# A change to a kernel

A Trainium2 kernel in raw Bass. Each change is traced through the code before it is run; then its result is given, and at the end why.

## The inputs

From the reference program:

~~~python
kernel_name = 'mk_adaln_ffn_d1_seqx_r2_4e7306'
~~~

The reference program's inputs, by name, type and shape:

~~~text
x: float32 [16, 512, 1024]
cond_1024: float32 [16, 512]
L0_cond_W3: float32 [512, 1024]
L0_cond_b3: float32 [1024]
L0_cond_W2: float32 [1024, 1024]
L0_cond_b2: float32 [1024]
L0_ffn_W_base: float32 [1024, 1024]
L0_ffn_b_base: float32 [1024]
L0_ffn_A_s: float32 [1024, 16]
L0_ffn_B_s: float32 [16, 1024]
L0_ffn_A_r: float32 [6, 1024, 16]
L0_ffn_B_r: float32 [6, 16, 1024]
L0_ffn_W_router: float32 [1024, 6]
L0_ffn_b_router: float32 [6]
~~~

## The kernel

This version passes the check below. Parts that the changes do not touch are left out, as marked.

~~~python
from contextlib import ExitStack
import concourse.bass as bass
from concourse import mybir
F32 = mybir.dt.float32
F32R = mybir.dt.float32r
ALU = mybir.AluOpType
ACT = mybir.ActivationFunctionType
AX = mybir.AxisListType
P = 128
NPROD = 7
H = 4
G11, G22, G12, G21 = range(4)
ONTO = (2, 3, 4, 6)
BATCH_OF = {G11: 0, G21: 0, G12: 1, G22: 1}
HALF_OF = {G11: 0, G21: 1, G12: 0, G22: 1}
C11, C12, C22, C21 = range(4)
GB, GA = range(2)
Q11, Q12, Q21, Q22 = range(4)
def adaln_ffn(nc, xT, condT, w3, w2, b2, wbase, bbase, acat, bcat, brouter, outT, E, R):
    NB, K, _, T = xT.shape
    NP = NB // 2
    D = K * P
    QK = w3.shape[1]
    AC = P
    assert E + (E + 1) * R <= AC
    TT = T // P
    HALF = K // 2
    OPS = NPROD * H
    LAST = NP - 1
    ALL = 2 * NP
    y_dram = nc.dram_tensor("y_scratch", (NB, K, P, T), F32, kind="Internal").ap()
    hw_dram = nc.dram_tensor("hw_scratch", (NB, AC, T), F32, kind="Internal").ap()
    logits_dram = nc.dram_tensor("logits_scratch", (NB, E, T), F32, kind="Internal").ap()
    gates_dram = nc.dram_tensor("gates_scratch", (NB, E, T), F32, kind="Internal").ap()
    with ExitStack() as ctx:
        def sb(name, shape, dt=F32, stack=ctx):
            return stack.enter_context(nc.sbuf_tensor(name, shape, dt))
        def sem(name):
            return ctx.enter_context(nc.semaphore(name))
# ... lines 40 to 96 left out
        earlier = sb("earlier", [P, E, E], F32, stage1)
# ... lines 98 to 108 left out
        stage2 = ExitStack()
        sb("pad5", [P, D], F32, stage2)
        low_raw = sb("low_raw", [AC, D], F32, stage2)
        sb("pad6", [P, T], F32, stage2)
        ha_raw = sb("ha_raw", [AC, T], F32, stage2)
        hb_raw = sb("hb_raw", [AC, T], F32, stage2)
        stage2.close()
        low_hi = sb("low_hi", [AC, D], F32R)
        low_lo = sb("low_lo", [AC, D], F32R)
        ha_hi = sb("ha_hi", [AC, T], F32R)
        ha_lo = sb("ha_lo", [AC, T], F32R)
        hb_lo = sb("hb_lo", [AC, T], F32R)
        hb_hi = sb("hb_hi", [AC, T], F32R)
        hd = sb("hd", [AC, T])
        ps = ctx.enter_context(nc.psum_tensor("ps", [P, 8, T], F32))
        Z_BANK = 4
        H_BANK = {GA: 6, GB: 7}
        Q_BANK, QT_BANK, WARM_BANK = 4, 6, 0
        q_tok = [ps[:, QT_BANK + h, 0:HALF * NB].rearrange("p (m b) -> p m b", b=NB) for h in range(2)]
        warm_set = sem("warm_set")
        cond_loaded = sem("cond_loaded")
        bias_loaded = sem("bias_loaded")
        w3_loaded = [sem(f"w3_loaded{n}") for n in range(2 * QK)]
        w2_loaded = [sem(f"w2_loaded{n}") for n in range(3 * H)]
        q_sum = sem("q_sum")
        q_copied = sem("q_copied")
        q_turned = sem("q_turned")
        q_biased = sem("q_biased")
        q_ready = sem("q_ready")
        first_hi_done = sem("first_hi_done")
        w2_hi_done = sem("w2_hi_done")
        s4_hi_done = sem("s4_hi_done")
        s3_hi_done = sem("s3_hi_done")
        a22_hi_done = sem("a22_hi_done")
        w2_lo_done = sem("w2_lo_done")
        s2_hi_done = sem("s2_hi_done")
        s1_hi_done = sem("s1_hi_done")
        s1_made = sem("s1_made")
        s2_made = sem("s2_made")
        s4_made = sem("s4_made")
        s3_made = sem("s3_made")
        const_step = sem("const_step")
        grow_set = sem("grow_set")
        x_loaded = [sem(f"x_loaded{t}") for t in range(4 * H)]
        first_sum = sem("first_sum")
        first_mean = sem("first_mean")
        first_x1 = sem("first_x1")
        x_scaled = {q: sem(f"x_scaled{q}") for q in (G11, G22, G21)}
        shift_made = [sem(f"shift_made{q}") for q in ("a1", "b2", "t1", "a2")]
        shift2_made = sem("shift2_made")
        t1_made = sem("t1_made")
        t2_made = sem("t2_made")
        t3_made = sem("t3_made")
        t4_made = sem("t4_made")
        hi_done = sem("hi_done")
        lo_done = sem("lo_done")
        op_used = sem("op_used")
        bank_done = sem("bank_done")
        p0_copied = sem("p0_copied")
        u2_copied = sem("u2_copied")
        u4_copied = sem("u4_copied")
        c11_done = sem("c11_done")
        relu_done = sem("relu_done")
        c12_done = sem("c12_done")
        c22_done = sem("c22_done")
        c21_done = sem("c21_done")
        buf1_stored = [sem(f"buf1_stored{j}") for j in range(H)]
        buf2_stored = [sem(f"buf2_stored{j}") for j in range(H)]
        buf3_stored = [sem(f"buf3_stored{j}") for j in range(H)]
        a_loaded = sem("a_loaded")
        a_hi_made = sem("a_hi_made")
        a_made = sem("a_made")
        yhi_done = sem("yhi_done")
        ylo_done = sem("ylo_done")
        y_used = sem("y_used")
        h_copied = sem("h_copied")
        logits_stored = sem("logits_stored")
        logits_loaded = sem("logits_loaded")
        gate_step = sem("gate_step")
        shift_ready = sem("shift_ready")
        exp_done = sem("exp_done")
        gates_ready = sem("gates_ready")
        gates_stored = sem("gates_stored")
        grow_loaded = sem("grow_loaded")
        hw_ready = sem("hw_ready")
        hw_stored = [sem("hwb_stored"), sem("hwa_stored")]
        wl_loaded = [sem(f"wl_loaded{n}") for n in range(NPROD)]
        wh_loaded = [sem(f"wh_loaded{n}") for n in range(NPROD)]
        wb_s1 = sem("wb_s1")
        wb_s2 = sem("wb_s2")
        wb_s4 = sem("wb_s4")
        wb_s3 = sem("wb_s3")
        wb_hi_done = sem("wb_hi_done")
        wb_lo_done = sem("wb_lo_done")
        low_loaded = sem("low_loaded")
        low_hi_done = sem("low_hi_done")
        low_done = sem("low_done")
        ha_loaded = sem("ha_loaded")
        hb_loaded = sem("hb_loaded")
        hd_loaded = sem("hd_loaded")
        hd_made = sem("hd_made")
        lr_hi_done = sem("lr_hi_done")
        lr_lo_done = sem("lr_lo_done")
        lr_done = sem("lr_done")
        c11_low = sem("c11_low")
        c11_out = sem("c11_out")
        x12_loaded = [sem(f"x12_loaded{j}") for j in range(H)]
        x22_added = sem("x22_added")
        x21_added = sem("x21_added")
        last_half_stored = sem("last_half_stored")
        def slot(g, n, k):
            return H * ((g + n) % 2) + k
        def op_no(g, n, k):
            return OPS * g + H * n + k + 1
        def used_no(g, n, k):
            return (H - 1) * (NPROD * g + n) + k + 1
        def group_no(g, n, j):
            return OPS * g + H * n + j + 1
        def four(g, j):
            return H * g + j + 1
        def scaled_no(i, q, k):
            return H * (i - (q == G11)) + k + 1
        def y_no(i, c, j):
            return 4 * H * i + H * c + j + 1
        def gate_no(i, w):
            return 2 * i + w + 1
        def loads(g, q, n=0):
            if g < NP:
                return 16 * (g + 1)
            return 16 * (NP + {G11: 1, G21: 1, G12: 3, G22: 2}[q] * (g - NP) + n + 1)
        tile = lambda q, k: H * q + k
        STEPS = 10
        WB_ORDER = (0, 1, 3, 2, 4, 5, 6)
        wb_no = lambda n, k: H * WB_ORDER.index(n) + k + 1
        block = ctx.enter_context(nc.Block())
        @block.sync
        def _(sp):
            def load_x(i, q, k):
                sp.dma_start(src[:, tile(q, k), :], xT[2 * i + BATCH_OF[q], H * HALF_OF[q] + k]
                             ).then_inc(x_loaded[tile(q, k)], 16)
            def load_y(p, q, k):
                if q == G11:
                    sp.wait_ge(buf1_stored[k], 16 * (2 * p + 1))
                elif q == G12:
                    sp.wait_ge(buf1_stored[k], 16 * (2 * p + 2))
                elif q == G22:
                    sp.wait_ge(buf3_stored[k], 16 * (p + 1))
                else:
                    sp.wait_ge(buf2_stored[k], 16 * (p + 1))
                sp.dma_start(src[:, tile(q, k), :], y_dram[2 * p + BATCH_OF[q], H * HALF_OF[q] + k]
                             ).then_inc(x_loaded[tile(q, k)], 16)
            def load_next(i, q, k):
                if i < LAST:
                    load_x(i + 1, q, k)
                else:
                    load_y(0, q, k)
            def load_w3(h, k):
                sp.dma_start(w3_raw[:, h, k], w3[h, k]).then_inc(w3_loaded[h * QK + k], 16)
            def load_w2(q, raw, k):
                sp.dma_start(raw[:, k, :], w2[q // 2, H * (q % 2) + k]).then_inc(w2_loaded[H * min(q, Q21) + k], 16)
            def load_quadrant(out, q, done):
                first = K * (q // 2) + H * (q % 2)
                sp.dma_start(out, wbase[first:first + H].rearrange("k p w -> p k w")).then_inc(done, 16)
            def store_logits(i, w):
                sp.wait_ge(h_copied, gate_no(i, w))
                sp.dma_start(logits_dram[2 * i + (w == GB)], h_sb[w][0:E, :]).then_inc(logits_stored, 16)
            def load_logits(i, w):
                n = gate_no(i, w)
                sp.wait_ge(logits_stored, 16 * n)
                if n > 1:
                    sp.wait_ge(exp_done, n - 1)
                sp.dma_start(logits[:], logits_dram[2 * i + (w == GB)].rearrange("e (p t) -> p e t", t=TT)
                             ).then_inc(logits_loaded, 16)
            def store_gates(i, w):
                sp.wait_ge(gates_ready, gate_no(i, w))
                sp.dma_start(gates_dram[2 * i + (w == GB)].rearrange("e (p t) -> p e t", t=TT), wtok[:]
                             ).then_inc(gates_stored, 16)
            def load_grow(i, w):
                n = gate_no(i, w)
                sp.wait_ge(gates_stored, 16 * n)
                if n > 1:
                    sp.wait_ge(hw_ready, n - 1)
                else:
                    sp.wait_ge(grow_set, 2)
                for e in range(E):
                    sp.dma_start(grow[E + e * R:E + (e + 1) * R, :],
                                 gates_dram[2 * i + (w == GB), e].partition_broadcast(R)).then_inc(grow_loaded, 16)
            def store_hw(i, w):
                sp.wait_ge(hw_ready, gate_no(i, w))
                sp.dma_start(hw_dram[2 * i + (w == GB)], h_sb[w][:]).then_inc(hw_stored[w], 16)
            load_w3(0, 0)
            load_w3(0, 2)
            load_w3(1, 0)
            load_x(0, G11, 0)
            load_w3(1, 2)
            for k in range(1, H):
                load_x(0, G11, k)
                load_w2(Q11, r11, k)
            for k in range(H):
                load_x(0, G21, k)
                load_w2(Q12, r12, k)
            for k in range(H):
                load_x(0, G12, k)
            for k in range(H):
                load_x(0, G22, k)
            for k in range(H):
                load_w2(Q21, r21, k)
                load_w2(Q22, r22, k)
            sp.dma_start(b2_sb[:], b2).then_inc(bias_loaded, 16)
            sp.dma_start(bb_sb[:], bbase).then_inc(bias_loaded, 16)
            sp.dma_start(br_sb[:], brouter.partition_broadcast(P)).then_inc(bias_loaded, 16)
            sp.dma_start(a_raw[:], acat).then_inc(a_loaded, 16)
            def store_c11(i, j):
                sp.wait_ge(relu_done, four(i, j))
                sp.dma_start(y_dram[2 * i, j], buf1[:, j, :]).then_inc(buf1_stored[j], 16)
            def pair(i):
# ... lines 325 to 328 left out
                if last:
                    sp.wait_ge(bank_done, group_no(i, 0, H - 1))
                    load_quadrant(wl_raw[:, 0], Q11, wl_loaded[0])
                for j in range(H if i > 0 else 2):
# ... lines 333 to 347 left out
                if last:
                    sp.wait_ge(bank_done, group_no(i, 2, H - 1))
                    load_quadrant(wl_raw[:, 2], Q21, wl_loaded[2])
                    load_quadrant(wh_raw[:, 2], Q22, wh_loaded[2])
# ... lines 352 to 360 left out
                for k in range(H):
                    sp.wait_ge(lo_done, op_no(i, 5, k))
                    load_next(i, G11, k)
                    if k == 0 and i > 0:
                        load_grow(i - 1, GA)
                    if k > 0:
# ... lines 367 to 374 left out
                for k in range(H):
                    sp.wait_ge(lo_done, op_no(i, 6, k))
                    load_next(i, G21, k)
                    if k == 0 and i > 0:
                        store_hw(i - 1, GA)
                    if k > 0:
# ... lines 381 to 388 left out
                if last:
                    sp.wait_ge(bank_done, group_no(i, 5, H - 1))
                    load_quadrant(wl_raw[:, 5], Q11, wl_loaded[5])
                    load_quadrant(wh_raw[:, 5], Q21, wh_loaded[5])
# ... lines 393 to 397 left out
            def load_ha(p):
                if p == 0:
                    sp.wait_ge(y_used, y_no(LAST, C21, H - 1))
                else:
                    sp.wait_ge(bank_done, group_no(NP + p - 1, 6, H - 1))
                sp.wait_ge(hw_stored[GA], 16 * (p + 1))
                sp.dma_start(ha_raw[:], hw_dram[2 * p]).then_inc(ha_loaded, 16)
            def load_hb(p):
                if p > 0:
                    sp.wait_ge(bank_done, group_no(NP + p - 1, 5, H - 1))
                    sp.wait_ge(hw_stored[GB], 16 * (p + 1))
                else:
                    sp.wait_ge(hw_stored[GB], 16 * NP)
                sp.dma_start(hb_raw[:], hw_dram[2 * p + 1]).then_inc(hb_loaded, 16)
            def load_hd(p):
                if p > 0:
                    sp.wait_ge(lr_lo_done, 3 * p)
                else:
                    sp.wait_ge(c21_done, four(LAST, H - 1))
                sp.dma_start(hd[:], hw_dram[2 * p]).then_inc(hd_loaded, 16)
            def pair2(p):
# ... lines 419 to 434 left out
                for k in range(H):
                    sp.wait_ge(lo_done, op_no(g, 3, k))
                    sp.dma_start(src[:, tile(G12, k), :], xT[2 * p, k]).then_inc(x_loaded[tile(G12, k)], 16)
                    if k == 1 and p == 0:
                        store_gates(LAST, GB)
                if p == 0:
# ... lines 441 to 492 left out
        def _(pool):
# ... lines 494 to 503 left out
            def shift_of(i, q, ks=range(H)):
                for k in ks:
                    if q == G12:
                        pool.wait_ge(t1_made, four(i, k))
                    else:
                        pool.wait_ge(x_scaled[q], scaled_no(i, q, k))
                at = slice(H * q + ks[0], H * q + ks[0] + len(ks))
                nc.gpsimd.tensor_scalar(shift[:, at], vsum[:, at], 1.0 / T, None,
                                        ALU.mult).then_inc(shift_made[q], len(ks))
            def shift2_of(i, ks=range(H)):
                k = ks[-1]
                pool.wait_ge(shift_made[G22], four(i, k))
                pool.wait_ge(shift_made[G12], four(i, k))
                nc.gpsimd.tensor_tensor(shift2[:, ks[0]:k + 1], shift[:, H * G22 + ks[0]:H * G22 + k + 1],
                                        shift[:, H * G12 + ks[0]:H * G12 + k + 1], ALU.subtract
                                        ).then_inc(shift2_made, len(ks))
            def w2_high(n, raw, k):
                nc.gpsimd.tensor_copy(w_hi[:, n, k, :], raw[:, k, :]).then_inc(w2_hi_done, 1)
# ... lines 522 to 538 left out
        def _(act):
            def x_scale(i, q, k):
                t = tile(q, k)
                act.wait_ge(x_loaded[t], 16 * (i + 1))
                if i == 0:
                    act.wait_ge(q_ready, 1 + HALF_OF[q])
                nc.scalar.activation(src[:, t, :], src[:, t, :], ACT.Identity,
                                     scale=qn[:, H * HALF_OF[q] + k, 2 * i + BATCH_OF[q]:2 * i + BATCH_OF[q] + 1],
                                     accum_out=vsum[:, t:t + 1]).then_inc(x_scaled[q], 1)
            def free(g, n, k):
                if k < H - 1:
                    act.wait_ge(op_used, used_no(g, n, k) - 2 * (H - 1))
                else:
                    act.wait_ge(bank_done, group_no(g, n, H - 1) - 2 * H)
            def high(g, n, k, first=False):
                func, source, shifted = ACT.Copy, src, False
                if n == 2:
                    source, t = buf3, k
# ... lines 557 to 565 left out
                elif g < NP:
                    act.wait_ge(shift_made[q], four(g - (n == 0), k))
                    shifted = True
                elif n == 3:
                    act.wait_ge(t1_made, four(g, k))
                else:
                    act.wait_ge(x_loaded[t], loads(g, q))
                    func = ACT.Copy if n == 0 else ACT.Relu
                if not first:
                    free(g, n, k)
                if shifted:
# ... lines 577 to 598 left out
            def copy_p0(g, j):
                act.wait_ge(bank_done, group_no(g, 0, j))
                if g > 0:
                    act.wait_ge(buf1_stored[j], 16 * 2 * g)
                if 0 < g <= NP:
                    act.wait_ge(y_used, y_no(g - 1, C12, j))
                nc.scalar.activation(buf1[:, j, :], ps[:, j, :], ACT.Copy).then_inc(p0_copied, 1)
            def copy_u2(g, j):
                act.wait_ge(bank_done, group_no(g, 2, j))
                if g > 0:
                    act.wait_ge(buf2_stored[j], 16 * g)
                if 0 < g <= NP:
                    act.wait_ge(y_used, y_no(g - 1, C21, j))
                nc.scalar.activation(buf2[:, j, :], ps[:, j, :], ACT.Copy).then_inc(u2_copied, 1)
            def copy_u4(g, j):
                act.wait_ge(bank_done, group_no(g, 3, j))
                if g == 0:
                    nc.scalar.activation(src[:, tile(G12, j), :], ps[:, j, :], ACT.Copy).then_inc(u4_copied, 1)
                    return
                act.wait_ge(t4_made, four(g, j))
                act.wait_ge(t3_made, four(g, j))
                act.wait_ge(lo_done, op_no(g, 2, j))
                nc.scalar.activation(buf3[:, j, :], ps[:, j, :], ACT.Copy).then_inc(u4_copied, 1)
            def relu(i, j):
                act.wait_ge(c11_done, four(i, j))
                nc.scalar.activation(buf1[:, j, :], buf1[:, j, :], ACT.Relu).then_inc(relu_done, 1)
            def c12(i, j):
                act.wait_ge(bank_done, group_no(i, 4, j))
                act.wait_ge(buf1_stored[j], 16 * (2 * i + 1))
                act.wait_ge(y_used, y_no(i, C11, j))
                nc.scalar.activation(buf1[:, j, :], ps[:, j, :], ACT.Relu, bias=b2_sb[:, j:j + 1]
                                     ).then_inc(c12_done, 1)
            def copy_h(i, w):
                act.wait_ge(y_used, y_no(i, C22 if w == GB else C21, H - 1))
                if i > 0:
                    act.wait_ge(hw_stored[w], 16 * i)
                nc.scalar.activation(h_sb[w][:], ps[0:AC, H_BANK[w], :], ACT.Copy).then_inc(h_copied, 1)
            def exponent(i, w):
                act.wait_ge(shift_ready, gate_no(i, w))
                nc.scalar.activation(ex[:], logits[:], ACT.Exp).then_inc(exp_done, 1)
            def first_hi(k):
                act.wait_ge(first_x1, k + 1)
                act.wait_ge(first_mean, k + 1)
                nc.scalar.activation(act_hi[:, slot(0, 0, k), :], src[:, tile(G11, k), :], ACT.Identity,
                                     bias=shift[:, tile(G11, k):tile(G11, k) + 1]).then_inc(hi_done, 1)
            def first_w2(k):
                act.wait_ge(w2_loaded[H * Q11 + k], 16)
                nc.scalar.activation(w_hi[:, 0, k, :], r11[:, k, :], ACT.Copy).then_inc(first_hi_done, 1)
            def first_total(k):
                t = tile(G11, k)
                act.wait_ge(x_loaded[t], 16)
                nc.scalar.activation(act_lo[:, slot(0, 1, k), :], src[:, t, :], ACT.Copy,
                                     accum_out=vsum[:, t:t + 1]).then_inc(first_sum, 1)
# ... lines 652 to 662 left out
            act.wait_ge(q_sum, 2)
            nc.scalar.activation(qrow[:, D // 2:D], ps[0:NB, Q_BANK + 1, :], ACT.Copy).then_inc(q_copied, 1)
            first_total(2)
            first_hi(1)
# ... lines 667 to 672 left out
            for k in range(1, H):
                x_scale(0, G21, k)
                high(0, 1, k - 1, True)
            high(0, 1, H - 1, True)
            for k in range(H):
                x_scale(0, G22, k)
            for j in range(H):
                copy_p0(0, j)
            def sum_high(n, raw, k):
                act.wait_ge(s2_made if n == 2 else s1_made, k + 1)
                nc.scalar.activation(w_hi[:, n, k, :], raw[:, k, :], ACT.Copy
                                     ).then_inc(s2_hi_done if n == 2 else s1_hi_done, 1)
# ... lines 685 to 693 left out
            def wb_high(n, k):
                if n == 3:
                    act.wait_ge(bank_done, group_no(LAST, 3, H - 1))
                    act.wait_ge(wb_s1, k + 1)
                elif n == 2:
# ... lines 699 to 707 left out
            def s3_high(k):
                act.wait_ge(s3_made, k + 1)
                nc.scalar.activation(w_hi[:, 5, k, :], r21[:, k, :], ACT.Copy).then_inc(s3_hi_done, 1)
            def pair(i):
# ... lines 712 to 773 left out
                else:
# ... lines 775 to 801 left out
                    for j in range(H):
# ... lines 803 to 805 left out
                        if j in (1, 2):
                            y_high(i, C11, j + 1)
                        if not last:
                            x_scale(i + 1, G22, j)
                    y_high(i, C12, 0)
                    c12(i, H - 1)
                    y_high(i, C12, 1)
                    for j in range(H):
                        high(i, 6, j)
                        if j >= 2:
                            y_high(i, C12, j)
                        if not last:
                            x_scale(i + 1, G11, j)
                        else:
                            wb_high(3, j)
                    y_high(i, C22, 0)
                    for j in range(H):
                        high(i + 1, 0, j)
                        if j > 0:
                            y_high(i, C22, j)
                        if not last:
                            x_scale(i + 1, G21, j)
                        else:
# ... lines 829 to 831 left out
            def lr_high_a(p):
                act.wait_ge(ha_loaded, 16 * (p + 1))
                if p > 0:
                    act.wait_ge(bank_done, group_no(NP + p - 1, 6, H - 1))
                nc.scalar.activation(ha_hi[:], ha_raw[:], ACT.Copy).then_inc(lr_hi_done, 1)
            def lr_high_b(p):
                act.wait_ge(hb_loaded, 16 * (p + 1))
                if p > 0:
                    act.wait_ge(bank_done, group_no(NP + p - 1, 5, H - 1))
                else:
                    act.wait_ge(gates_ready, 2 * NP)
                nc.scalar.activation(hb_hi[:], hb_raw[:], ACT.Copy).then_inc(lr_hi_done, 1)
            def lr_high_d(p):
                act.wait_ge(hd_made, p + 1)
                act.wait_ge(lr_done, four(p, H - 1))
                nc.scalar.activation(ha_hi[:], hd[:], ACT.Copy).then_inc(lr_hi_done, 1)
            def pair2(p):
                g = NP + p
                if p == 0:
                    y_high(LAST, C21, 0)
                for j in range(H):
                    high(g, 1, j)
                    if p == 0 and j == 0:
                        copy_h(LAST, GB)
                    elif p == 0:
# ... lines 857 to 866 left out
                if p == 0:
                    exponent(LAST, GB)
                    act.wait_ge(low_loaded, 16)
                    nc.scalar.activation(low_hi[:], low_raw[:], ACT.Copy).then_inc(low_hi_done, 1)
                lr_high_a(p)
                for j in range(H):
# ... lines 873 to 878 left out
                for j in range(H):
                    high(g, 4, j)
                    if j > 0:
                        copy_u4(g, j - 1)
                    if j == 2 and p > 0:
                        lr_high_b(p)
                if p == 0:
# ... lines 886 to 905 left out
        def _(dve):
            def condition(h):
                part = q1[:, h * HALF:(h + 1) * HALF, :]
                scaled = qn[:, h * HALF:(h + 1) * HALF, :]
                bias = b3_sb[:, h * HALF:(h + 1) * HALF].unsqueeze(2).to_broadcast([P, HALF, NB])
                dve.wait_ge(q_turned, h + 1)
                nc.vector.tensor_tensor(part, q_tok[h], bias, ALU.add).then_inc(q_biased, 1)
                dve.wait_ge(q_biased, 2 * h + 1)
                nc.vector.tensor_scalar(scaled, part, 0.0, float(T), ALU.max, ALU.mult).then_inc(q_biased, 1)
                nc.vector.tensor_scalar(part, part, 0.0, None, ALU.max).then_inc(q_ready, 1)
            def first_w2_low(k):
                dve.wait_ge(first_hi_done, k + 1)
                nc.vector.tensor_tensor(w_lo[:, 0, k, :], r11[:, k, :], w_hi[:, 0, k, :].bitcast(F32),
                                        ALU.subtract).then_inc(w2_lo_done, 1)
# ... lines 920 to 933 left out
            def low(g, n, k):
# ... lines 935 to 940 left out
                dve.wait_ge(hi_done, op_no(g, n, k))
                if g < NP and n in (0, 1, 3, 4):
                    nc.vector.scalar_tensor_tensor(act_lo[:, s, :], source, shift[:, t:t + 1],
                                                   act_hi[:, s, :].bitcast(F32), ALU.add,
                                                   ALU.subtract).then_inc(lo_done, 1)
                elif g >= NP and n in (1, 4):
                    nc.vector.scalar_tensor_tensor(act_lo[:, s, :], source, 0.0, act_hi[:, s, :].bitcast(F32),
                                                   ALU.max, ALU.subtract).then_inc(lo_done, 1)
# ... lines 949 to 980 left out
            def t3(g, k):
                t = tile(G11, k)
                dve.wait_ge(t2_made, four(g, k))
                if g < NP:
                    nc.vector.scalar_tensor_tensor(src[:, t, :], buf3[:, k, :], shift[:, t:t + 1], src[:, t, :],
                                                   ALU.subtract, ALU.subtract).then_inc(t3_made, 1)
                else:
                    nc.vector.tensor_tensor(src[:, t, :], buf3[:, k, :], src[:, t, :], ALU.subtract
                                            ).then_inc(t3_made, 1)
            def t4(g, k):
                dve.wait_ge(lo_done, op_no(g, 1, k))
                if g < NP:
                    t = tile(G21, k)
                    nc.vector.scalar_tensor_tensor(src[:, t, :], src[:, t, :], shift[:, t:t + 1], buf3[:, k, :],
                                                   ALU.add, ALU.subtract).then_inc(t4_made, 1)
                else:
                    nc.vector.scalar_tensor_tensor(src[:, tile(G21, k), :], src[:, tile(G21, k), :], 0.0,
                                                   buf3[:, k, :], ALU.max, ALU.subtract).then_inc(t4_made, 1)
            def add_bank(bank, bias, buf, done):
                nc.vector.scalar_tensor_tensor(buf, ps[:, bank, :], bias, buf, ALU.add, ALU.add).then_inc(done, 1)
            def c11(g, j):
                dve.wait_ge(p0_copied, four(g, j))
                dve.wait_ge(bank_done, group_no(g, 1, j))
                bias = b2_sb if g < NP else bb_sb
                add_bank(Z_BANK + (j % 2 if g > 0 else j), bias[:, j:j + 1], buf1[:, j, :], c11_done)
            def c22(g, j):
                dve.wait_ge(u4_copied, four(g, j))
                dve.wait_ge(bank_done, group_no(g, 5, j))
                bias = b2_sb if g < NP else bb_sb
                if g == 0:
                    dve.wait_ge(t4_made, j + 1)
                    nc.vector.scalar_tensor_tensor(buf3[:, j, :], ps[:, j, :], bias[:, H + j:H + j + 1],
                                                   src[:, tile(G12, j), :], ALU.add, ALU.add).then_inc(c22_done, 1)
                else:
                    add_bank(j, bias[:, H + j:H + j + 1], buf3[:, j, :], c22_done)
            def c21(g, j):
                dve.wait_ge(u2_copied, four(g, j))
                dve.wait_ge(bank_done, group_no(g, 6, j))
                bias = b2_sb if g < NP else bb_sb
                add_bank(j, bias[:, H + j:H + j + 1], buf2[:, j, :], c21_done)
            def y_low(i, c, j):
# ... lines 1022 to 1030 left out
                y = {C11: buf1, C12: buf1, C22: buf3, C21: buf2}[c][:, j, :]
                lo = {C11: buf1_lo, C12: buf1_lo, C22: buf3_lo, C21: buf2_lo}[c][:, j, :]
                hi = yhi[:, (y_no(i, c, j) - 1) % 2, :].bitcast(F32)
                if c in (C11, C12):
                    nc.vector.tensor_tensor(lo, y, hi, ALU.subtract).then_inc(ylo_done, 1)
                else:
                    nc.vector.scalar_tensor_tensor(lo, y, 0.0, hi, ALU.max,
                                                   ALU.subtract).then_inc(ylo_done, 1)
            over_experts = [P, TT, E]
            pairs = [P, TT, E, E]
            by_token = lambda v: v[:].rearrange("p e t -> p t e")
            def gate_logits(i, w):
                n = gate_no(i, w)
                dve.wait_ge(logits_loaded, 16 * n)
                tok = by_token(logits)
                nc.vector.tensor_tensor(tok, tok, br_sb[:, :].unsqueeze(1).to_broadcast(over_experts),
                                        ALU.add).then_inc(gate_step, 1)
                dve.wait_ge(gate_step, STEPS * (n - 1) + 1)
                nc.vector.reduce_max(lmax[:], tok, axis=AX.X).then_inc(gate_step, 1)
                dve.wait_ge(gate_step, STEPS * (n - 1) + 2)
                nc.vector.tensor_tensor(tok, tok, lmax[:, :].unsqueeze(2).to_broadcast(over_experts),
                                        ALU.subtract).then_inc(shift_ready, 1)
# ... lines 1053 to 1055 left out
                def then_next(ins):
                    step[0] += 1
                    ins.then_inc(gate_step, 1)
                    dve.wait_ge(gate_step, STEPS * (n - 1) + step[0])
# ... lines 1060 to 1078 left out
            def gate_apply(i, w):
                n = gate_no(i, w)
                h = h_sb[w]
                dve.wait_ge(grow_loaded, 16 * E * n)
                nc.vector.tensor_tensor(h[:], h[:], grow[:], ALU.mult).then_inc(hw_ready, 1)
            nc.vector.memset(zeros[:], 0.0).then_inc(warm_set, 1)
            dve.wait_ge(q_sum, 1)
            nc.vector.tensor_copy(qrow[:, 0:D // 2], ps[0:NB, Q_BANK, :]).then_inc(q_copied, 1)
            dve.wait_ge(cond_loaded, 16)
            condition(0)
            def first_scale(k):
                t = tile(G11, k)
                dve.wait_ge(x_loaded[t], 16)
                dve.wait_ge(q_ready, 1)
                dve.wait_ge(first_sum, k + 1)
                nc.vector.tensor_scalar(src[:, t, :], src[:, t, :], qn[:, k, 0:1], None,
                                        ALU.mult).then_inc(first_x1, 1)
                nc.vector.tensor_tensor(shift[:, t:t + 1], vsum[:, t:t + 1], q1[:, k, 0:1],
                                        ALU.mult).then_inc(first_mean, 1)
# ... lines 1098 to 1116 left out
            def sums(k):
                dve.wait_ge(w2_loaded[H * Q21 + k], 32)
                nc.vector.tensor_tensor(s12[:, k, :], r21[:, k, :], r22[:, k, :], ALU.add).then_inc(s1_made, 1)
                dve.wait_ge(s1_made, k + 1)
                nc.vector.tensor_tensor(s2[:, k, :], s12[:, k, :], r11[:, k, :], ALU.subtract).then_inc(s2_made, 1)
# ... lines 1122 to 1176 left out
            def wb_low(n, k):
                dve.wait_ge(wb_hi_done, wb_no(n, k))
                nc.vector.tensor_tensor(w_lo[:, n, k, :], wl_raw[:, 2 if n == 3 else n, k, :],
                                        w_hi[:, n, k, :].bitcast(F32), ALU.subtract).then_inc(wb_lo_done, 1)
            def wb_sum_1(k):
                dve.wait_ge(wl_loaded[2], 16)
                dve.wait_ge(wh_loaded[2], 16)
                nc.vector.tensor_tensor(wl_raw[:, 2, k, :], wl_raw[:, 2, k, :], wh_raw[:, 2, k, :],
                                        ALU.add).then_inc(wb_s1, 1)
            def wb_sum_2(k):
                dve.wait_ge(wb_lo_done, wb_no(3, k))
                dve.wait_ge(wh_loaded[2], 32)
                nc.vector.tensor_tensor(wl_raw[:, 2, k, :], wl_raw[:, 2, k, :], wh_raw[:, 2, k, :],
                                        ALU.subtract).then_inc(wb_s2, 1)
            def wb_sum_4(k):
                dve.wait_ge(wb_s2, k + 1)
                dve.wait_ge(wl_loaded[4], 16)
                nc.vector.tensor_tensor(wl_raw[:, 4, k, :], wl_raw[:, 4, k, :], wl_raw[:, 2, k, :],
                                        ALU.subtract).then_inc(wb_s4, 1)
            def wb_sum_3(k):
                dve.wait_ge(wl_loaded[5], 16)
                dve.wait_ge(wh_loaded[5], 16)
                nc.vector.tensor_tensor(wl_raw[:, 5, k, :], wl_raw[:, 5, k, :], wh_raw[:, 5, k, :],
                                        ALU.subtract).then_inc(wb_s3, 1)
            def pair(i):
# ... lines 1202 to 1275 left out
                else:
                    for j in range(H):
                        low(i + 1, 0, j)
                        if j > 0 and i == LAST:
                            y_low(i, C22, j)
                            c21(i, j - 1)
# ... lines 1282 to 1284 left out
                        t1(i + 1, j)
                        if i == LAST and j < H - 1:
                            wb_sum_2(j + 1)
                if i == LAST:
# ... lines 1289 to 1292 left out
            def lr_low_a(p):
                dve.wait_ge(lr_hi_done, 3 * p + 1)
                nc.vector.tensor_tensor(ha_lo[:], ha_raw[:], ha_hi[:].bitcast(F32),
                                        ALU.subtract).then_inc(lr_lo_done, 1)
            def lr_low_b(p):
                dve.wait_ge(hb_loaded, 16 * (p + 1))
                dve.wait_ge(hd_loaded, 16 * (p + 1))
                nc.vector.tensor_tensor(hd[:], hd[:], hb_raw[:], ALU.subtract).then_inc(hd_made, 1)
                dve.wait_ge(hd_made, p + 1)
                dve.wait_ge(lr_hi_done, 3 * p + 2)
                nc.vector.tensor_tensor(hb_lo[:], hb_raw[:], hb_hi[:].bitcast(F32),
                                        ALU.subtract).then_inc(lr_lo_done, 1)
            def lr_low_d(p):
                dve.wait_ge(lr_hi_done, 3 * p + 3)
                nc.vector.tensor_tensor(ha_lo[:], hd[:], ha_hi[:].bitcast(F32), ALU.subtract).then_inc(lr_lo_done, 1)
            def c11_add_low(p, j):
                dve.wait_ge(c11_done, four(NP + p, j))
                dve.wait_ge(lr_done, four(p, j))
                nc.vector.tensor_tensor(buf1[:, j, :], ps[:, Z_BANK + j % 2, :], buf1[:, j, :],
                                        ALU.add).then_inc(c11_low, 1)
            def c11_add_x(p, j):
                dve.wait_ge(c11_low, four(p, j))
                dve.wait_ge(x_loaded[tile(G12, j)], loads(NP + p, G12, 1))
                nc.vector.tensor_tensor(buf1[:, j, :], src[:, tile(G12, j), :], buf1[:, j, :],
                                        ALU.add).then_inc(c11_out, 1)
            def c12_out(p, j):
                dve.wait_ge(bank_done, group_no(NP + p, 4, j))
                dve.wait_ge(x12_loaded[j], 16 * (p + 1))
                add_bank(j, bb_sb[:, j:j + 1], buf1[:, j, :], c12_done)
            def u4_add_x(p, j):
                dve.wait_ge(u4_copied, four(NP + p, j))
                dve.wait_ge(x_loaded[tile(G12, j)], loads(NP + p, G12, 2))
                nc.vector.tensor_tensor(buf3[:, j, :], src[:, tile(G12, j), :], buf3[:, j, :],
                                        ALU.add).then_inc(x22_added, 1)
            def u2_add_x(p, j):
                dve.wait_ge(u2_copied, four(NP + p, j))
                dve.wait_ge(x_loaded[tile(G22, j)], loads(NP + p, G22, 1))
                nc.vector.tensor_tensor(buf2[:, j, :], src[:, tile(G22, j), :], buf2[:, j, :],
                                        ALU.add).then_inc(x21_added, 1)
            def pair2(p):
# ... lines 1333 to 1336 left out
                for j in range(H):
                    low(g, 1, j)
                    if p == 0 and j > 0:
                        y_low(LAST, C21, j)
                    t2(g, j)
                for j in range(H):
                    low(g, 2, j)
                    if p == 0 and j == 0:
                        gate_logits(LAST, GB)
                    if j == H - 1:
                        if p == 0:
                            dve.wait_ge(low_hi_done, 1)
                            nc.vector.tensor_tensor(low_lo[:], low_raw[:], low_hi[:].bitcast(F32),
                                                    ALU.subtract).then_inc(low_done, 1)
                            lr_low_a(p)
# ... lines 1352 to 1358 left out
                for j in range(H):
# ... lines 1360 to 1362 left out
                    if j > 0:
                        c11_add_low(p, j - 1)
                    if j == 0 and p == 0:
                        gate_weights(LAST, GB)
                    elif j == 2 and p == 0:
                        gate_logits(LAST, GA)
                c11_add_low(p, H - 1)
# ... lines 1370 to 1375 left out
                        wb_low(4, j)
                        if j == 2:
                            gate_weights(LAST, GA)
                lr_low_b(p)
                if p == 0:
                    for k in range(H):
                        wb_sum_3(k)
                    for j in range(H):
                        low(g, 5, j)
                        wb_low(5, j)
                for j in range(H):
                    if p > 0:
                        low(g, 5, j)
                    elif j == 0:
                        c12_out(p, j)
                    u4_add_x(p, j)
                    u2_add_x(p, j)
                    if j > 0:
                        c12_out(p, j if p == 0 else j - 1)
                if p > 0:
                    c12_out(p, H - 1)
                for j in range(H):
                    low(g, 6, j)
                    if j > 0:
                        dve.wait_ge(x22_added, four(p, j - 1))
                        c22(g, j - 1)
                    if j == 2:
                        lr_low_d(p)
                    if p == 0:
                        wb_low(6, j)
                dve.wait_ge(x22_added, four(p, H - 1))
                c22(g, H - 1)
                if p == 0:
                    gate_apply(LAST, GA)
                dve.wait_ge(x21_added, four(p, H - 1))
                for j in range(H):
                    if p < LAST:
                        low(g + 1, 0, j)
                    if j > 0:
                        c21(g, j - 1)
                    if p < LAST:
                        t1(g + 1, j)
            for p in range(NP):
                pair2(p)
            dve.wait_ge(bank_done, group_no(ALL - 1, 6, H - 1))
            for h in range(2):
                part = slice(h * T // 2, (h + 1) * T // 2)
                nc.vector.scalar_tensor_tensor(buf2[:, H - 1, part], ps[:, H - 1, part], bb_sb[:, K - 1:K],
                                               buf2[:, H - 1, part], ALU.add, ALU.add).then_inc(c21_done, 1)
        @block.tensor
        def _(pe):
            def three(out, wh, wl, a_h, a_l, start, stop, onto=False):
                nc.tensor.matmul(out, wh, a_h, start=start, stop=False, skip_group_check=onto)
                nc.tensor.matmul(out, wh, a_l, start=False, stop=False, skip_group_check=onto)
                return nc.tensor.matmul(out, wl, a_h, start=False, stop=stop, skip_group_check=onto)
            def project(h, ks):
                for k in ks:
                    pe.wait_ge(w3_loaded[h * QK + k], 16)
                    mm = nc.tensor.matmul(ps[0:NB, Q_BANK + h, :], cond_sb[:, k, :], w3_raw[:, h, k, :],
                                          start=(k == 0), stop=(k == QK - 1))
                if k == QK - 1:
                    mm.then_inc(q_sum, 1)
            def turn(h):
                pe.wait_ge(q_copied, h + 1)
                for m in range(HALF):
                    cols = slice((h * HALF + m) * P, (h * HALF + m + 1) * P)
                    tr = nc.tensor.transpose(q_tok[h][:, m, :], qrow[:, cols], ident[0:NB, 0:NB])
                tr.then_inc(q_turned, 1)
            def warm(count):
                for _ in range(count):
                    nc.tensor.matmul(ps[:, WARM_BANK, :], zeros[:, 0:P], zeros[:], start=True, stop=True)
            pe.wait_ge(warm_set, 1)
            warm(6)
            pe.wait_ge(cond_loaded, 16)
            project(0, range(QK))
            project(1, (0,))
            pe.wait_ge(const_step, 3)
            turn(0)
            project(1, range(1, QK))
            warm(1)
            def bank_free(g, n, j):
                if n == 0:
                    if g > 0:
                        pe.wait_ge(c21_done, four(g - 1, j))
                elif n == 1:
                    if g == 0:
                        pe.wait_ge(q_ready, 2)
                    elif j >= 2:
                        pe.wait_ge(c11_done, four(g, j - 2))
                    elif g == 1:
                        pe.wait_ge(c11_done, H)
                    elif g <= NP:
                        pe.wait_ge(c11_done, four(g - 1, j + 2))
                    else:
                        pe.wait_ge(c11_low, four(g - NP - 1, j + 2))
                elif n == 2:
                    pe.wait_ge(p0_copied, four(g, j))
                elif n == 3:
                    pe.wait_ge(u2_copied, four(g, j))
                elif n == 4:
                    pe.wait_ge(u4_copied, four(g, j))
                elif n == 5:
                    pe.wait_ge(c12_done, four(g, j))
                else:
                    pe.wait_ge(c22_done, four(g, j))
            def group(g, n, j, low_rank=None):
                bank_free(g, n, j)
                bank = j if n != 1 else Z_BANK + j % 2
                cols = slice(j * P, (j + 1) * P)
                for k in range(H):
                    if j == 0:
                        pe.wait_ge(lo_done, op_no(g, n, k))
                        if g == 0:
                            pe.wait_ge(w2_lo_done, H * n + k + 1)
                        elif g == NP:
                            pe.wait_ge(wb_lo_done, wb_no(n, k))
                    s = slot(g, n, k)
                    mm = three(ps[:, bank, :], w_hi[:, n, k, cols], w_lo[:, n, k, cols], act_hi[:, s, :],
                               act_lo[:, s, :], k == 0 and n not in ONTO, k == H - 1 and low_rank is None, n in ONTO)
                    if j == H - 1 and k < H - 1:
                        mm.then_inc(op_used, 1)
                if low_rank is not None:
                    f, count, hi, lo = low_rank
                    if j == 0:
                        pe.wait_ge(lr_lo_done, count)
                    cols = slice((H * f + j) * P, (H * f + j + 1) * P)
                    mm = three(ps[:, bank, :], low_hi[:, cols], low_lo[:, cols], hi[:, :], lo[:, :], False, True,
                               n in ONTO)
                mm.then_inc(bank_done, 1)
            def first_groups(n):
                onto = n in ONTO
                for k in range(H):
                    pe.wait_ge(lo_done, op_no(0, n, k))
                    pe.wait_ge(w2_lo_done, H * n + k + 1)
                    for j in range(H):
                        if k == 0:
                            bank_free(0, n, j)
                        cols = slice(j * P, (j + 1) * P)
                        mm = three(ps[:, Z_BANK + j if n == 1 else j, :], w_hi[:, n, k, cols], w_lo[:, n, k, cols],
                                   act_hi[:, slot(0, n, k), :], act_lo[:, slot(0, n, k), :], k == 0 and not onto,
                                   k == H - 1, onto)
                        if k == H - 1:
                            mm.then_inc(bank_done, 1)
                    if k < H - 1:
                        mm.then_inc(op_used, 1)
                    if k == 0 and n == 0:
                        turn(1)
            def project_y(i, c, j):
                w = GA if c in (C11, C21) else GB
                f = j if c in (C11, C12) else H + j
                if f == 0:
                    if i > 0:
                        pe.wait_ge(h_copied, gate_no(i - 1, w))
                    else:
                        pe.wait_ge(c11_done, H_BANK[w] - Z_BANK + 1)
                pe.wait_ge(ylo_done, y_no(i, c, j))
                buf = {C11: buf1_lo, C12: buf1_lo, C22: buf3_lo, C21: buf2_lo}[c]
                s = (y_no(i, c, j) - 1) % 2
                cols = slice(f * AC, (f + 1) * AC)
                three(ps[0:AC, H_BANK[w], :], a_hi[:, cols], a_lo[:, cols], yhi[:, s, :], buf[:, j, :],
                      f == 0, f == K - 1).then_inc(y_used, 1)
            def pair(i):
                if i == 0:
                    for n in range(3):
                        first_groups(n)
                else:
                    for j in range(H):
                        group(i, 0, j)
                        project_y(i - 1, C21, j)
                    for j in range(H):
                        group(i, 1, j)
                    for j in range(H):
                        group(i, 2, j)
                for j in range(H):
                    group(i, 3, j)
                tiles = [(c, j) for c in (C11, C12, C22) for j in range(H)]
                late = int(i == 0)
                for n in (4, 5, 6):
                    for j in range(H):
                        group(i, n, j)
                        at = H * (n - 4) + j - late
                        if at >= 0:
                            project_y(i, *tiles[at])
                if late:
                    project_y(i, *tiles[-1])
            for i in range(NP):
                pair(i)
            def low_rank_c11(p, j):
                if j == 0:
                    if p == 0:
                        pe.wait_ge(low_done, 1)
                    pe.wait_ge(lr_lo_done, 3 * p + 1)
                if j < 2:
                    pe.wait_ge(c11_done, four(NP + p, j + 2))
                else:
                    pe.wait_ge(c11_low, four(p, j - 2))
                cols = slice(j * P, (j + 1) * P)
                three(ps[:, Z_BANK + j % 2, :], low_hi[:, cols], low_lo[:, cols], ha_hi[:, :], ha_lo[:, :],
                      True, True).then_inc(lr_done, 1)
            def pair2(p):
                g = NP + p
                for j in range(H):
                    group(g, 0, j)
                    if p == 0:
                        project_y(LAST, C21, j)
                for j in range(H):
                    group(g, 1, j)
                for j in range(H):
                    group(g, 2, j)
                    low_rank_c11(p, j)
                for j in range(H):
                    group(g, 3, j)
                for j in range(H):
                    group(g, 4, j, (0, 3 * p + 2, hb_hi, hb_lo))
                for j in range(H):
                    group(g, 5, j, (1, 3 * p + 2, hb_hi, hb_lo))
                for j in range(H):
                    group(g, 6, j, (1, 3 * p + 3, ha_hi, ha_lo))
            for p in range(NP):
                pair2(p)
def kernel(x, cond_1024, L0_cond_W3, L0_cond_b3, L0_cond_W2, L0_cond_b2, L0_ffn_W_base, L0_ffn_b_base, L0_ffn_A_s,
           L0_ffn_B_s, L0_ffn_A_r, L0_ffn_B_r, L0_ffn_W_router, L0_ffn_b_router):
    import numpy as np
    import concourse.bacc as bacc
    from concourse import mybir as mb
    from concourse.bass_utils import run_bass_kernel_spmd as run
    x, cond, w3, b3, w2, b2, wbase, bbase, a_s, b_s, a_r, b_r, w_router, b_router = (
# ... lines 1603 to 1609 left out
    columns = lambda v: v.reshape(k, P).T
# ... lines 1611 to 1626 left out
    arrays = {f"in_{n}": np.ascontiguousarray(a) for n, a in arrays.items()}
    nc = bacc.Bacc("TRN2", target_bir_lowering=False, num_devices=1, dynamic_dma_scratch_size=1024)
    args = [nc.dram_tensor(n, a.shape, mb.dt.from_np(a.dtype), kind="ExternalInput").ap() for n, a in arrays.items()]
    out = nc.dram_tensor("outT", (nb, k, P, t), mb.dt.from_np(x.dtype), kind="ExternalOutput").ap()
    adaln_ffn(nc, *args, out, e, r)
    got = run(nc, [arrays], core_ids=[0]).results[0]["outT"]
    return np.ascontiguousarray(got.reshape(nb, d, t).transpose(0, 2, 1))
~~~

## The check

Each version is built for the chip and then run in the instruction-level simulator with its race detector on. The run must end, and the outputs must be finite and agree with the reference within bounds. A version can fail by a data race, a semaphore race, a deadlock, NaN or inf, wrong values, a read of memory that it has not written, or a refusal by the build. The simulator fills memory that was never written with NaN and refuses most reads of bytes that still belong to an earlier tile. The race detector takes semaphore waits and drains, with what follows from them, as order. Queue order serves between TensorE's matmuls and transposes, except in the row-tile case below; on another engine it does not order a compute instruction's write after an earlier compute instruction's read, whatever the distance. It also counts as data races, when nothing orders them, two engines on one PSUM bank and 32-partition quadrant, reads included; two matmuls from different row tiles of one tiling mode into one bank and quadrant; and two Pool instructions in which different Q7 cores both read or both write the same 16 partitions, the cores being counted from each operand's start partition. A wait on an engine's compute instruction covers its earlier compute instructions. Most reads of SBUF or PSUM bytes last written under another tensor's name are refused, padding included.

## Change 1, to the kernel above

~~~diff
--- before.py
+++ after.py
@@ -1478,6 +1478,15 @@
                     pe.wait_ge(c12_done, four(g, j))
                 else:
                     pe.wait_ge(c22_done, four(g, j))
+            def row_tiles(p, n, r):
+                f, h = (0, hb_hi) if n == 4 else (1, ha_hi)
+                for t in range(H):
+                    j = (t + r) % H
+                    rows = slice(t * 32, (t + 1) * 32)
+                    cols = slice((H * f + j) * P, (H * f + j + 1) * P)
+                    mm = nc.tensor.matmul(ps[:, j, :], low_lo[rows, cols], h[rows, :], start=False, stop=r == H - 1,
+                                          skip_group_check=True)
+                return mm
             def group(g, n, j, low_rank=None):
                 bank_free(g, n, j)
                 bank = j if n != 1 else Z_BANK + j % 2
@@ -1494,6 +1503,31 @@
                                act_lo[:, s, :], k == 0 and n not in ONTO, k == H - 1 and low_rank is None, n in ONTO)
                     if j == H - 1 and k < H - 1:
                         mm.then_inc(op_used, 1)
+                    if low_rank is not None and n == 6 and j == 2:
+                        if k == 0:
+                            pe.wait_ge(lr_lo_done, low_rank[1])
+                            bank_free(g, n, H - 1)
+                        row_tiles(g - NP, n, k)
+                if low_rank is not None and n != 5:
+                    f, count, hi, lo = low_rank
+                    if j == 0:
+                        pe.wait_ge(lr_lo_done, count)
+                    cols = slice((H * f + j) * P, (H * f + j + 1) * P)
+                    nc.tensor.matmul(ps[:, bank, :], low_hi[:, cols], hi[:, :], start=False, stop=False,
+                                     skip_group_check=True)
+                    mm = nc.tensor.matmul(ps[:, bank, :], low_hi[:, cols], lo[:, :], start=False, stop=True,
+                                          skip_group_check=True)
+                    if n == 4 and j == 1:
+                        for later in range(2, H):
+                            bank_free(g, n, later)
+                        for r in range(H):
+                            mm = row_tiles(g - NP, n, r)
+                        mm.then_inc(bank_done, 2)
+                    elif n == 6 and j == 2:
+                        mm.then_inc(bank_done, 3)
+                    elif j >= 2:
+                        mm.then_inc(bank_done, 1)
+                    return
                 if low_rank is not None:
                     f, count, hi, lo = low_rank
                     if j == 0:
~~~

### Trace

1. Hunk 1 adds `row_tiles(p, n, r)`. It issues four matmuls with 32 contraction rows each, from `low_lo` and `hb_hi` (n = 4) or `ha_hi` (n = 6), into banks `(t + r) % H`. Hunk 2 first adds, inside `group`, a round of `row_tiles` after each k for n = 6, j = 2, with waits on `lr_lo_done` and on bank 3. It then replaces the three low-rank matmuls for n in (4, 6) by two, adds four rounds for n = 4, j = 1, and redistributes the `bank_done` increments as 2, 3 and 1. n = 5 keeps the old code.

2. Coverage of the product. In round r, row tile t writes bank (t + r) % 4:
   - r = 0: tiles 0, 1, 2, 3 write banks 0, 1, 2, 3.
   - r = 1: banks 1, 2, 3, 0.
   - r = 2: banks 2, 3, 0, 1.
   - r = 3: banks 3, 0, 1, 2.

   Bank 0 gets tiles 0, 3, 2, 1, so all 128 rows of `low_lo` times the high part are summed once. The columns `(H * f + j) * P` use the bank's own j. f is 0 with `hb_hi` for n = 4 and 1 with `ha_hi` for n = 6, matching the calls `(0, 3 * p + 2, hb_hi, hb_lo)` and `(1, 3 * p + 3, ha_hi, ha_lo)`. The sum is complete.

3. Accumulation bits. `ONTO = (2, 3, 4, 6)` holds both n, so `k == 0 and n not in ONTO` gives start=False on these groups. No `first_mm` in banks 0 to 3 falls between the early rounds and the later full matmuls, so bank 3 may receive row tiles before its own group without losing them. The stop flag set at r = 3 before banks 2 and 3 are finished has no effect on the sum, and `skip_group_check=True` is passed. Values hold if the writes are ordered.

4. Operands. Both sides are F32R in SBUF and start at partitions 0, 32, 64 and 96 together, with 32 rows and 128 output columns. The Trainium skill (TensorE: Matmul & The Clock Gate) allows row tiles at exactly these start partitions. `low_lo` is written by DVE with `low_done`, which PE waits for at p = 0 in `low_rank_c11`. That closes the question of unwritten reads for it.

5. Are `hb_hi` and `ha_hi` ready? For n = 4, j = 0 waits `lr_lo_done` >= 3p + 2. `lr_low_b` raises it only after `lr_hi_done` >= 3p + 2, so `hb_hi` is made. For n = 6, j = 0 already waits 3p + 3, and the added wait repeats it. `ha_hi` is next overwritten behind `bank_done, group_no(NP + p - 1, 6, H - 1)`, and `hb_hi` behind group 5's last bank, so later writes follow these reads.

6. Early use of later banks. At n = 4, j = 1, the loop `for later in range(2, H)` waits `u4_copied` four(g, 2) and four(g, 3), so ACT has read banks 2 and 3. At n = 6, j = 2, `bank_free(g, n, H - 1)` waits `c22_done` four(g, 3), so DVE has finished with bank 3. Neither ACT nor DVE is left in the bank.

7. Could those waits lock? `copy_u4(g, j)` needs bank_done of group 3, t3 and t4 and lo_done of n = 2, none of which comes from n = 4. Its last call is in a part left out, but nothing printed makes it depend on bank 0 of n = 4. `c22(g, 3)` needs bank_done of group 5 and `x22_added`. In DVE order it comes before any `c21` of its own pair, and the n = 6 `low` and `high` calls need older groups only. No cycle appears in the printed lines.

8. Counting `bank_done`. For n = 4: j = 0 gives 0, j = 1 gives 2, j = 2 and j = 3 give 1 each, for a total of 4. For n = 6: 0, 0, 3, 1, again 4. The increment of 2 sits on the last row tile of round 3, after both own low-rank pairs. `c12_out(p, 0)` merely starts later. `op_used` still comes from j = 3, k < 3. Totals agree with `group_no`.

9. Are the row tiles ordered among themselves for n = 4? The lines are `for r in range(H): mm = row_tiles(g - NP, n, r)`, with no wait, drain or full-array matmul between rounds. At p = 0 the sequence is:
   - round 0: tile 0 to bank 0, tile 1 to bank 1, tile 2 to bank 2, tile 3 to bank 3;
   - round 1: tile 0 to bank 1, tile 1 to bank 2, tile 2 to bank 3, tile 3 to bank 0.

   Bank 1 is written by row tile 1 and, three instructions later, by row tile 0. The output is `ps[:, j, :]`, so all four quadrants and all T columns coincide. Tile 0's second matmul follows tile 0's first in queue order, which says nothing about tile 1's.

10. Does the rotation itself separate them? Within a round the banks differ, which is clean. Across the round boundary, tile 0 becomes free when its bank 0 stream ends, while tile 1 started slightly later and may still stream into bank 1. The Trainium skill's PSUM page says different row tiles cannot access one bank at the same time and that software must synchronise them, and it records a collision or wrong sums. The check likewise excludes row tiles from TensorE queue order. Nothing closes this pair. It recurs in a middle trip (round 1 tile 1 to bank 2, round 2 tile 0 to bank 2) and in the last (round 2 tile 1 to bank 3, round 3 tile 0 to bank 3).

11. For n = 6 the rounds are separated by the next k's `three(...)`, full-height matmuls into bank 2 that occupy all row groups. That spacing is of another kind than n = 4's back-to-back rounds. Whether it counts as order does not change the finding, because n = 4 is reached first.

12. Weighing: sums, counts, readiness and cross-engine bank ownership hold. The first fault is in pair2(0), n = 4, j = 1, where row tiles 1 and 0 write bank 1 with nothing between them. It is present on every schedule, since the missing order is in the PE program itself. The forecast is a data race on PSUM.

Verdict before the run: it fails with a data race (chance of passing: 7 in 100).

### Result

The version failed with a data race.

~~~text
PsumBankConflict: PSUM bank conflict (core 0): PE WRITE(ps) and the earlier PE WRITE(ps) both use PSUM bank 1, partitions 0-31, and nothing orders them: the earlier instruction is PE instruction #3329 and engine PE is only synchronized with PE instructions through #3299. PSUM collision: two Tensor Engine matmuls from different row tiles (stationary operands at SBUF partitions 32 and 0, tiling mode 32x128) write the same PSUM bank quadrant (partitions 0-127 and 0-127) without ordering. The PE array runs different row tiles of one tiling mode concurrently; on trn2 this is NRT error 1004 (PSUM_COLLISION) at 4 or more fp32 columns per matmul and silently wrong sums at 1-2 columns.
Prior Instruction I-13035 :  PE Matmult out=[dt.float32@ps_set+512:[[4096, 128], [1, 512]]] in=[dt.float32r@hb_hi_set+16384:[[512, 32], [1, 512]], dt.float32r@low_lo_set+32896:[[1024, 32], [1, 128]]] start_tensor_calc=False stop_tensor_calc=False tile_size=(32, 128) tile_position=(32, 0) 
Current Instruction I-13038 :  PE Matmult out=[dt.float32@ps_set+512:[[4096, 128], [1, 512]]] in=[dt.float32r@hb_hi_set:[[512, 32], [1, 512]], dt.float32r@low_lo_set+128:[[1024, 32], [1, 128]]] start_tensor_calc=False stop_tensor_calc=False tile_size=(32, 128) tile_position=(0, 0) 
~~~

## Trying a fix

Steps 9 and 10 found this fault: #3329 is round 0's tile at partition 32, I-13038 is round 1's at partition 0, both on bank 1. PE's order reaches only #3299. Each round needs a completion wait on its predecessor; n = 6 gets it too, since intervening full-height matmuls supply none.

~~~diff
--- before.py
+++ after.py
@@ -211,4 +211,5 @@
         lr_lo_done = sem("lr_lo_done")
         lr_done = sem("lr_done")
+        rows_done = sem("rows_done")
         c11_low = sem("c11_low")
         c11_out = sem("c11_out")
@@ -1481,4 +1482,6 @@
             def row_tiles(p, n, r):
                 f, h = (0, hb_hi) if n == 4 else (1, ha_hi)
+                if r > 0:
+                    pe.wait_ge(rows_done, (H - 1) * (2 * p + (n == 6)) + r)
                 for t in range(H):
                     j = (t + r) % H
@@ -1487,4 +1490,6 @@
                     mm = nc.tensor.matmul(ps[:, j, :], low_lo[rows, cols], h[rows, :], start=False, stop=r == H - 1,
                                           skip_group_check=True)
+                if r < H - 1:
+                    mm.then_inc(rows_done, 1)
                 return mm
             def group(g, n, j, low_rank=None):
~~~

Rounds 0 to 2 each raise rows_done on their last matmul, and the next round waits for 6p + r at n = 4 or 6p + 3 + r at n = 6, so earlier row tiles are complete. Round 3 keeps only its bank_done increment. Bank evacuations and waits separate the last round from the next set. One semaphore more should fit. The main risk is a hidden second fault, perhaps in left-out lines, so a pass is likely but not certain. Chance of passing: 86 in 100.

The patched version passed the check.

The run confirms in the simulator that the patch cures the fault and keeps the tiles at n = 4 and n = 6; it was not run on a chip. It gives up overlap across round boundaries. "Round 3 keeps only its bank_done increment" holds at n = 4; at n = 6 round 3 has none. That the full-height matmuls "supply none" is unproven.

## Why change 1 failed

The deciding rule is that TensorE queue order does not separate different row tiles of one tiling mode on one bank and quadrant. The check, the message and the Trainium skill (PSUM page) all state it. Before the change these lines used full-height `three(...)` matmuls, so no row tiles existed here.

A chip can be harmed: the skill measured error 1004 for such writes at 4 or more fp32 columns, and these matmuls have 512.

The trace in hindsight. The forecast was right. Step 9 decided it, and step 10 supplied the rule.

Step 7 rested partly on left-out lines for the last `copy_u4`. Step 11 left open whether the full-height `three(...)` between n = 6 rounds orders them. The failing run stopped at n = 4, so it does not settle this, and the patched version adds `rows_done` waits there too, so that form without waits was not run. The pass does support, for the simulator, the coverage in step 2 and the increments in step 8, for n = 4 as well as n = 6.

To carry over. When a full-height matmul is split into 32-row tiles that rotate over PSUM banks, check each round boundary for two different row tiles on one bank and quadrant; distinct banks within a round are not enough, and a completion wait between rounds is needed where nothing else orders them.
